# A change to a kernel

A Trainium2 kernel in raw Bass. Each change is traced through the code before it is run; then its result is given, and at the end why.

## The inputs

The reference program's inputs, by name, type and shape:

~~~text
x: float32 [8, 256, 256]
ctx_1024: float32 [8, 256, 256]
L0_xattn_Wq: float32 [256, 256]
L0_xattn_bq: float32 [256]
L0_xattn_Wk: float32 [256, 256]
L0_xattn_bk: float32 [256]
L0_xattn_Wv: float32 [256, 256]
L0_xattn_bv: float32 [256]
L0_xattn_Wo: float32 [256, 256]
L0_xattn_bo: float32 [256]
L0_ffn_router_w1: float32 [256, 128]
L0_ffn_router_w2: float32 [128, 16]
L0_ffn_w1: float32 [16, 256, 512]
L0_ffn_w2: float32 [16, 256, 512]
L0_ffn_w3: float32 [16, 512, 256]
L1_xattn_Wq: float32 [1024, 256]
L1_xattn_bq: float32 [1024]
L1_xattn_Wk: float32 [1024, 256]
L1_xattn_bk: float32 [1024]
L1_xattn_Wv: float32 [1024, 256]
L1_xattn_bv: float32 [1024]
L1_xattn_Wo: float32 [256, 1024]
L1_ffn_router_w: float32 [8, 256]
L1_ffn_w1: float32 [256, 3072]
L1_ffn_w2: float32 [3072, 256]
L2_ffn_ln_gamma: float32 [256]
L2_ffn_ln_beta: float32 [256]
L2_ffn_fc1_q: int32 [256, 1024]
L2_ffn_fc1_scales: float32 [2, 1024]
L2_ffn_fc1_bias: float32 [1024]
L2_ffn_fc2_q: int32 [1024, 256]
L2_ffn_fc2_scales: float32 [8, 256]
L2_ffn_fc2_bias: float32 [256]
L3_xattn_in_proj_weight: float32 [768, 256]
L3_xattn_in_proj_bias: float32 [768]
L3_xattn_out_proj_weight: float32 [256, 256]
L3_xattn_out_proj_bias: float32 [256]
L3_ffn_weight: float32 [256, 256]
L3_ffn_bias: float32 [256]
~~~

## The kernel

This version passes the check below. Parts that the changes do not touch are left out, as marked.

~~~python
from contextlib import ExitStack
import concourse.bass as bass
from concourse import mybir
P = 128
F32 = mybir.dt.float32
F32R = mybir.dt.float32r
I32 = mybir.dt.int32
U32 = mybir.dt.uint32
ALU = mybir.AluOpType
ACT = mybir.ActivationFunctionType
AX = mybir.AxisListType
B, S, D = 8, 256, 256
TILES = B * S // P
KC = D // P
TB = S // P
EPS = 1e-5
BANK = 512
def first(n):
    return isinstance(n, int) and n == 0
# ... lines 20 to 24 left out
def norm_stats(nc, dve, src, sem, buf, tile0, n, count, at=0):
    for j in range(n):
        last = nc.vector.bn_stats(buf.stats[:, at + j, :], src[:, tile0 + j, :])
# ... lines 28 to 31 left out
        last = nc.vector.bn_aggr(buf.mv[:, at + j, :], buf.stats[:, at + j, :])
# ... lines 33 to 35 left out
def norm_rstd(nc, pool, chip, sem, buf, n, count, at=0):
    pool.wait_ge(sem["veps"], count + 1)
    nc.gpsimd.tensor_tensor(buf.rstd[:, at:at + n], buf.veps[:, at:at + n], chip.minus_half[:, 0:n], ALU.pow).then_inc(sem["rstd"], 1)
def norm_apply(nc, dve, src, sem, buf, tile0, n, count, out, sem_out, at=0):
    dve.wait_ge(sem["rstd"], count + 1)
    for j in range(n):
        last = nc.vector.tensor_scalar(out[:, j, :], src[:, tile0 + j, :], buf.mv[:, at + j, 0:1], buf.rstd[:, at + j:at + j + 1],
                                       ALU.subtract, ALU.mult)
    last.then_inc(sem_out, 1)
def early_norms(nc):
    at = -(-nc.sbuf_base // 32) * 32
    buf, words = Bufs(), 0
# ... lines 48 to 63 left out
    buf.words = words
# ... lines 65 to 70 left out
    norm_apply(nc, dve, chip.x, sem, chip.early, g * GT, GT, g, chip.early.hn[:, g * GT:(g + 1) * GT, :], sem["hn"], g * GT)
# ... lines 72 to 85 left out
def norm_buffers(nc, ctx, stage, n):
    buf = Bufs()
    buf.stats = ctx.enter_context(nc.sbuf_tensor(f"{stage}_stats", [P, n, 6], F32))
    buf.mv = ctx.enter_context(nc.sbuf_tensor(f"{stage}_mv", [P, n, 2], F32))
    buf.veps = ctx.enter_context(nc.sbuf_tensor(f"{stage}_veps", [P, n], F32))
    buf.rstd = ctx.enter_context(nc.sbuf_tensor(f"{stage}_rstd", [P, n], F32))
    return buf
def wide_front(nc, chip, ctx, stage):
    p = Bufs()
    p.at = (nc.sbuf_usable_end - 3 * 4 * KC * S) // 32 * 32
# ... lines 96 to 101 stand in the diff
def head_attention(nc, chip, stage, w, prefetch, p):
    H, HD = 16, 64
    SCALE = HD ** -0.5
    E = H * HD
    NCH = E // P
    HPC = P // HD
    NU = NCH * TB
    NB = 2
    NPROB = 4
    NPB = 2
    LAG = 3
    CPR = BANK // S
    NKQ = NCH // CPR
    NV = TB * E // BANK
    STEP = {"hT": 6, ("k", 0): 7, ("q", 0): 8, ("k", 1): 10, ("q", 1): 11, ("v", 0): 12, ("k", 2): 13, ("v", 1): 14, ("q", 2): 15,
            ("k", 3): NU + 1, ("q", 3): NU + 2, ("v", 2): NU + LAG, ("v", 3): NU + LAG + 1}
    rounds = list(STEP)
    early = ["hT", ("q", 0)]
    FIRST_STEP = {("q", 1): 0, ("k", 2): 1, ("q", 2): 2, ("k", 3): 3, ("q", 3): 4}
# ... lines 121 to 129 stand in the diff
    def rows(h):
        return (slice(0, HD), slice(HD, P)) if h % 2 == 0 else (slice(HD, P), slice(0, HD))
    COPIES = {"k": 6, "q": 4}
    def rounds_at(s, b, more, delay=0):
# ... lines 134 to 141 stand in the diff
        def pb(name, shape):
            return ctx.enter_context(nc.psum_tensor(f"{stage}_{name}", shape, F32))
        nb = norm_buffers(nc, ctx, stage, TB)
        hn = sb("hn", [P, TB, D])
        hT_hi, hT_lo = sb("hT_hi", [P, KC, S], F32R), sb("hT_lo", [P, KC, S], F32R)
        ctxT, ctx_hi, ctx_lo = p.ctxT, p.ctx_hi, p.ctx_lo
        fresh = {what: [sb(f"{what}_fresh_{n}", [P, CPR, S], F32R) for n in ("hi", "lo")] for what in "kq"}
# ... lines 149 to 151 left out
        vb = sb("vb", [P, TB, E])
        prob = sb("prob", [P, NPROB, 2, S])
        probT = sb("probT", [P, 2, KC, 2, S])
        oT_hi = sb("oT_hi", [P, NCH, TB, P], F32R)
        oT_lo_late = sb("oT_lo", [P, NCH - w.oT_early, TB, P], F32R)
        nmax = sb("nmax", [P, NPROB, 2])
        rsum = sb("rsum", [P, NPROB, 2])
        rinv = sb("rinv", [P, NPROB, 2])
# ... lines 160 to 162 left out
        ps_p = [pb(f"proj{i}", [P, BANK]) for i in range(NPB)]
        ahead = dict(zip(p.rounds, (p.banks[i] for i in (2, 3, 4, 5, 0, 1))))
        assert nc.sbuf_base <= p.at
# ... lines 166 to 180 stand in the diff
            return ps_p[order(f).index(name) % NPB]
        def projected(f, name):
# ... lines 183 to 189 stand in the diff
            if name == "hT":
# ... lines 191 to 197 stand in the diff
        block = ctx.enter_context(nc.Block())
        @block.sync
        def _(sp):
            def context(f):
                if not first(f):
                    sp.wait_ge(sem["ctx_lo"], f)
                for kc in range(KC):
                    sp.dma_start(ctxT[:, kc, :], chip.ctxT_dram[kc * P:(kc + 1) * P, bass.ds(f * S, S)]).then_inc(sem["ctx"], 16)
# ... lines 206 to 209 left out
            def place(f, what, i, parts=("hi", "lo")):
                sp.wait_ge(sem[what + "_lo"], f * NCH + (i + 1) * CPR)
                hi, lo = fresh[what]
                for half in range(2):
                    own, other = rows(half)
                    heads = slice(2 * CPR * i + half, 2 * CPR * (i + 1), 2)
# ... lines 216 to 223 stand in the diff
                    if s == LAG + 2 and part is not None:
# ... lines 225 to 230 stand in the diff
            places(0, True)
            n = prefetch.beside(sp, sem["wload"])
            for b in range(1, B - 1):
# ... lines 234 to 240 stand in the diff
        def _(pe):
            def claim(f, name):
                r = order(f).index(name)
                if r >= NPB:
                    pe.wait_ge(*consumed(f, order(f)[r - NPB]))
                elif not first(f):
                    last_of_bank = order(f - 1)[r::NPB][-1]
                    pe.wait_ge(*consumed(f - 1, last_of_bank))
                    if r == OUT:
                        after(pe, sem["xadd"], f - 1)
                return ps_p[r % NPB]
            def front(f, name):
                if name == "hT":
                    pe.wait_ge(sem["hn"], f + 1)
                else:
                    if name == ("k", 0) or first(f) and name == ("k", 2):
                        pe.wait_ge(sem["ctx_lo"], f + 1)
                    if name == ("q", 0):
                        pe.wait_ge(sem["hT_lo"], f + 1)
                    W, W_hi, W_lo = weights[name[0]]
# ... lines 261 to 281 left out
            def scores(b, u):
# ... lines 283 to 286 left out
                after(pe, sem["prob"], b * NU + u + 1 - NB)
# ... lines 288 to 291 left out
                last.then_inc(sem["score"], 1)
            def transposes(b, u):
                pe.wait_ge(sem["probn"], b * NU + u + 1)
                after(pe, sem["probT"], b * NU + u - 1)
                for i in range(2):
                    for kc in range(KC):
                        last = nc.tensor.transpose(ps_T[u % 2][:, kc, i, :], prob[:, u % NPROB, i, kc * P:(kc + 1) * P], chip.ident[:, :])
# ... lines 299 to 305 stand in the diff
                after(pe, sem["oT_lo"], b * NCH + c - 1)
                for kc in range(KC):
                    for i in range(2):
                        at = (2 * c + i) * HD
                        last = nc.tensor.matmul(ps_o[c % 2][i * HD:(i + 1) * HD, :], vb[:, kc, at:at + HD], probT[:, c % 2, kc, i, :],
                                                start=(kc == 0), stop=(kc == KC - 1))
                last.then_inc(sem["pv"], 1)
            def output(b):
# ... lines 314 to 321 stand in the diff
                        passes = (oT_hi[:, c, qt, :], w.Wo_hi), (oT_hi[:, c, qt, :], w.Wo_lo), (oT_lo(c)[:, qt, :], w.Wo_hi)
                        for n, (o, wt) in enumerate(passes):
                            last = nc.tensor.matmul(ps_p[OUT][:, qt * D:(qt + 1) * D], o, wt[:, c, :],
                                                    start=(c == 0 and n == 0), stop=(c == NCH - 1 and n == len(passes) - 1))
                last.then_inc(sem["out"], 1)
            def batch(b, more):
                for s in range(NU):
                    scores(b, s)
                    if s >= LAG:
                        transposes(b, s - LAG)
                    elif not first(b):
                        transposes(b - 1, NU + s - LAG)
                    if s == OUT_STEP and not first(b):
                        output(b - 1)
                    if s > LAG and (s - LAG) % TB == 0:
                        weighted_values(b, (s - LAG) // TB - 1)
                    elif s <= LAG and (NU + s - LAG) % TB == 0 and not first(b):
                        weighted_values(b - 1, (NU + s - LAG) // TB - 1)
                    for name, f in rounds_at(s, b, more):
                        front(f, name)
            for name in early:
                front(0, name)
# ... lines 344 to 353 stand in the diff
                if u % TB == 0:
# ... lines 355 to 357 left out
        def _(dve):
            def context_low(f):
                dve.wait_ge(sem["ctx_hi"], f + 1)
                nc.vector.tensor_tensor(ctx_lo[:, :, :], ctxT[:, :, :], ctx_hi[:, :, :].bitcast(F32), ALU.subtract).then_inc(sem["ctx_lo"], 1)
            def hT_low(f):
                dve.wait_ge(sem["hT_hi"], f + 1)
                nc.vector.tensor_tensor(hT_lo[:, :, :], bank(f, "hT")[:, :].rearrange("p (k s) -> p k s", k=KC), hT_hi[:, :, :].bitcast(F32),
                                        ALU.subtract).then_inc(sem["hT_lo"], 1)
# ... lines 366 to 386 left out
                dve.wait_ge(sem["score"], b * NU + u + 1)
                nc.vector.tensor_reduce(nmax[:, u % NPROB, :], ps_score[u % NB][:, :, :], AX.X, ALU.max, negate=True).then_inc(sem["nmax"], 1)
            def normalise(b, u):
                dve.wait_ge(sem["prob"], b * NU + u + 1)
                nc.vector.reciprocal(rinv[:, u % NPROB, :], rsum[:, u % NPROB, :]).then_inc(sem["rinv"], 1)
                dve.wait_ge(sem["rinv"], b * NU + u + 1)
                for i in range(2):
                    last = nc.vector.tensor_scalar(prob[:, u % NPROB, i, :], prob[:, u % NPROB, i, :], rinv[:, u % NPROB, i:i + 1], None, ALU.mult)
                last.then_inc(sem["probn"], 1)
            def low_output(b, c):
                dve.wait_ge(sem["oT"], b * NCH + c + 1)
                nc.vector.scalar_tensor_tensor(oT_lo(c), ps_o[c % 2][:, :].rearrange("p (q s) -> p q s", q=TB), w.bv[:, c:c + 1], oT_hi[:, c, :, :].bitcast(F32),
                                               ALU.add, ALU.subtract).then_inc(sem["oT_lo"], 1)
# ... lines 400 to 402 left out
                nc.vector.tensor_tensor(xt, xt, ps_p[OUT][:, :].rearrange("p (j d) -> p j d", j=TB), ALU.add).then_inc(sem["xadd"], 1)
            def batch(b, more):
                for s in range(NU):
                    largest(b, s)
                    for name, f in rounds_at(s, b, more, delay=1):
                        read_round(f, name)
                    if s >= 1:
                        normalise(b, s - 1)
                    elif not first(b):
                        normalise(b - 1, NU - 1)
                    if s > LAG + 1 and (s - 1 - LAG) % TB == 0:
                        low_output(b, (s - 1 - LAG) // TB - 1)
                    elif s <= LAG + 1 and (NU + s - 1 - LAG) % TB == 0 and not first(b):
                        low_output(b - 1, (NU + s - 1 - LAG) // TB - 1)
                    if more and s == 0:
                        if first(b):
                            for back in chip.x_back[1:]:
                                dve.wait_ge(back, 16)
                        norm_stats(nc, dve, chip.x, sem, nb, (b + 1) * TB, TB, b + 1)
                    if more and s == 2:
                        norm_apply(nc, dve, chip.x, sem, nb, (b + 1) * TB, TB, b + 1, hn, sem["hn"])
                    if s == OUT_STEP + 1 and not first(b):
                        add(b - 1)
                    if not more and s == NU - 3:
                        for what in "kq":
                            dve.wait_ge(*placed(B - 1, what, NKQ - 1))
                        early_stats(nc, dve, chip, e_sem, 0)
                    if not more and s == NU - 1:
                        early_apply(nc, dve, chip, e_sem, 0)
                    if more and s == CTX_STEP:
                        context_low(b + 1)
            dve.wait_ge(chip.x_back[0], 16)
            norm_stats(nc, dve, chip.x, sem, nb, 0, TB, 0)
            read_round(0, ("k", 0))
# ... lines 437 to 446 stand in the diff
                    low_output(B - 1, (s - 1 - LAG) // TB - 1)
                if s == NU + 1:
# ... lines 449 to 455 left out
        def _(act):
# ... lines 457 to 463 stand in the diff
                nc.scalar.copy(hT_hi[:, :, :], bank(f, "hT")[:, :].rearrange("p (k s) -> p k s", k=KC)).then_inc(sem["hT_hi"], 1)
            def high_part(what, f, c):
                act.wait_ge(*projected(f, (what, c // CPR)))
                ps, o = bank(f, (what, c // CPR)), c % CPR
                if o == 0:
                    if c > 0:
                        act.wait_ge(*placed(f, what, c // CPR - 1))
# ... lines 471 to 481 left out
                act.wait_ge(sem["nmax"], b * NU + u + 1)
# ... lines 483 to 485 left out
                last.then_inc(sem["prob"], 1)
            def keep_probT(b, u):
                c, hh, qt = unit(u)
                act.wait_ge(sem["T"], b * NU + u + 1)
                if qt == 0:
                    after(act, sem["pv"], b * NCH + c - 1)
                nc.scalar.copy(probT[:, c % 2, :, :, qt * P:(qt + 1) * P], ps_T[u % 2][:, :, :, :]).then_inc(sem["probT"], 1)
            def keep_output(b, c):
                act.wait_ge(sem["pv"], b * NCH + c + 1)
                nc.scalar.activation(oT_hi[:, c, :, :], ps_o[c % 2][:, :].rearrange("p (q s) -> p q s", q=TB), ACT.Identity,
                                     bias=w.bv[:, c:c + 1]).then_inc(sem["oT"], 1)
            def batch(b, more):
                for s in range(NU):
                    for name, f in rounds_at(s, b, more, delay=1):
                        read_round(f, name)
                    if s >= LAG:
                        keep_probT(b, s - LAG)
                    elif not first(b):
                        keep_probT(b - 1, NU + s - LAG)
                    exponentials(b, s)
                    if s > LAG and (s - LAG) % TB == 0:
                        keep_output(b, (s - LAG) // TB - 1)
                    elif s <= LAG and (NU + s - LAG) % TB == 0 and not first(b):
                        keep_output(b - 1, (NU + s - LAG) // TB - 1)
                    if more and s == CTX_STEP:
                        context_high(b + 1)
# ... lines 512 to 516 left out
            def place_first_queries():
                act.wait_ge(sem["q_hi"], CPR)
                for half in range(2):
                    own, other = rows(half)
                    act.dma_start(q2[own, slice(half, 2 * CPR, 2), :].bitcast(F32),
                                  fresh["q"][0][own, :, :].bitcast(F32)).then_inc(placed(0, "q", 0)[0], 16)
            def keep_first_v(i):
                act.wait_ge(*projected(0, ("v", i)))
                half, j = divmod(i, TB)
# ... lines 526 to 530 left out
            for i in range(1, NV):
                keep_first_v(i)
            read_round(0, ("q", 0))
# ... lines 534 to 543 stand in the diff
                if u % TB == 0:
                    keep_output(B - 1, u // TB - 1)
        @block.gpsimd
        def _(pool):
            chip.sems.clear_last_stage(nc)
            norm_rstd(nc, pool, chip, sem, nb, TB, 0)
            norm_rstd(nc, pool, chip, sem, nb, TB, 1)
# ... lines 551 to 557 stand in the diff
def narrow_head_attention(nc, chip, stage, w, prefetch, late=(), x_rest=(), linear=None, out=None, start=(), ready=None):
    H, HD = 16, 16
    SCALE = HD ** -0.5
    E = H * HD
    NCH = E // P
    NPAIR = H // 2
    NT = B * NPAIR
    PPU = 4
# ... lines 566 to 570 left out
    RING = 4
    NPT = 4
    NO = 4
    NV = 3
    NPROJ = 3
    LAG = 7
    HALF = 64
    K1, K2 = 3 * HD, 3 * HD + 2
    STRIP = 2 * HD
# ... lines 580 to 595 left out
    BLOCK, TOP, TINY = 32, 7.5, 1e-30
# ... lines 597 to 620 left out
        def sb(name, shape, dt=F32):
            return ctx.enter_context(nc.sbuf_tensor(f"{stage}_{name}", shape, dt))
# ... lines 623 to 630 left out
            hn = sb("hn", [P, TB, D])
            hT_hi, hT_lo = sb("hT_hi", [P, KC, S], F32R), sb("hT_lo", [P, KC, S], F32R)
            ctxT = sb("ctxT", [P, KC, S])
            ctx_hi, ctx_lo = sb("ctx_hi", [P, KC, S], F32R), sb("ctx_lo", [P, KC, S], F32R)
# ... lines 635 to 639 left out
        vb = sb("vb", [P, NV, TB, H, STRIP])
        probT = sb("probT", [P, NPT, 2, KC, S])
        osb = sb("osb", [P, NO, S])
        on = sb("on", [P, 2, TB, P])
        oT = sb("oT", [P, NCH, TB, P])
        nmax = sb("nmax", [P, 2, TB, 2 * PPU])
        m_hi, m_lo = (sb(n, [2 * PPU, 2, S], F32R) for n in ("m_hi", "m_lo"))
        rinv = sb("rinv", [P, 2, 2 * TB * PPU])
# ... lines 648 to 662 left out
        sem = {**stage_semaphores(nc, chip, stage, " ".join(name for name in names.split() if name not in made)), **made}
        l_sem = {name: sem["l_" + name] for name in "stats aggr veps rstd hn".split()} if linear else None
        e_sem = {name: sem["e_" + name] for name in "stats aggr veps rstd hn".split()} if start else None
        projected = {"hT": "hTp", "q": "qp", "k": "kp", "v": "vp", "mT": "mTp", "OT": "OTp", "BT": "BTp", "out": "outp", "XT": "XTp", "lin": "linp"}
        consumed = {"hT": "hT_lo", "q": "q_lo", "k": "k_lo", "v": "vb", "mT": "m_lo", "OT": "on", "BT": "oT", "out": "xadd", "XT": "kept", "lin": "l_xadd"}
# ... lines 668 to 678 left out
                after(sp, sem["ctx_lo"], f)
                for kc in range(KC):
                    sp.dma_start(ctxT[:, kc, :], chip.ctxT_dram[kc * P:(kc + 1) * P, f * S:(f + 1) * S]).then_inc(sem["ctx"], 16)
# ... lines 682 to 729 left out
                    pe.wait_ge(sem["hn"], n + 1)
# ... lines 731 to 736 left out
                        pe.wait_ge(sem["W_lo"], "kqv".index(kind) + 1)
# ... lines 738 to 741 left out
                        pe.wait_ge(sem["ctx_lo"], n + 1)
# ... lines 743 to 751 left out
                    pe.wait_ge(sem["nmax"], 2 * PPU * (n + 1))
# ... lines 753 to 761 left out
                    pe.wait_ge(sem["on"], n + 1)
# ... lines 763 to 776 left out
                        pe.wait_ge(sem["late"], 16 * len(late))
                    pe.wait_ge(sem["oT"], NCH * (n + 1))
# ... lines 779 to 791 left out
                        pe.wait_ge(sem["nmax"], 2 * (T - 1) + i + 1)
# ... lines 793 to 810 left out
                    last_s.then_inc(sem["score"], 1)
# ... lines 812 to 816 left out
                    pe.wait_ge(sem["vb"], f + 1)
# ... lines 818 to 823 left out
                last.then_inc(sem["pv"], 1)
# ... lines 825 to 836 left out
                dve.wait_ge(sem["W_hi"], "kqv".index(kind) + 1)
                if kind == "q":
                    nc.vector.tensor_scalar(w.bq, w.bq, SCALE, None, ALU.mult).then_inc(sem["bq"], 1)
                    nc.vector.scalar_tensor_tensor(lo, W, SCALE, hi[:, :, :].bitcast(F32), ALU.mult, ALU.subtract).then_inc(sem["W_lo"], 1)
                else:
                    nc.vector.tensor_tensor(lo, W, hi[:, :, :].bitcast(F32), ALU.subtract).then_inc(sem["W_lo"], 1)
            def hT_low(f):
                dve.wait_ge(sem["hT_hi"], f + 1)
                nc.vector.tensor_tensor(hT_lo[:, :, :], bank("hT", f)[:, :].rearrange("p (k s) -> p k s", k=KC),
                                        hT_hi[:, :, :].bitcast(F32), ALU.subtract).then_inc(sem["hT_lo"], 1)
# ... lines 847 to 1172 left out
def expert_choice_ffn(nc, chip, stage, w, prefetch, heads, p):
    E, CAP, FF = 16, 64, 512
    RH = 128
    NF = FF // P
    SLOTS = B * CAP // P
    SN = SLOTS * P
# ... lines 1179 to 1181 left out
    with ExitStack() as ctx:
        def sb(name, shape, dt=F32):
            return ctx.enter_context(nc.sbuf_tensor(f"{stage}_{name}", shape, dt))
# ... lines 1185 to 1191 left out
        prob = sb("prob", [P, S])
        nmax = sb("nmax", [P, 1])
        rsum = sb("rsum", [P, 1])
        rinv = sb("rinv", [P, 1])
# ... lines 1196 to 1204 left out
        rows = hn[:, 0:2 * SLOTS, :].rearrange("p (q s) d -> p q s d", q=2)
        z = hn[:, 2 * SLOTS:4 * SLOTS, :].rearrange("p (q s) d -> p q s d", q=2)
        rowsT_hi, rowsT_lo = (sb(f"rowsT_{n}", [P, KC, SN], F32R) for n in ("hi", "lo"))
        gate = sb("gate", [P, 2, SN])
        y = sb("y", [P, 2, SN])
        y_hi = sb("y_hi", [P, NF, SN], F32R)
# ... lines 1211 to 1232 stand in the diff
                sp.dma_start(chip.h_rows.rearrange("(t p) d -> p t d", p=P)[:, g * GT:(g + 1) * GT, :],
                             hn[:, g * GT:(g + 1) * GT, :]).then_inc(sem["saved"], 16)
            sp.dma_start(chip.x_rows.rearrange("(t p) d -> p t d", p=P), chip.x[:, :, :]).then_inc(sem["x_saved"], 16)
            def load(e):
# ... lines 1237 to 1242 stand in the diff
            for kc in range(KC):
                sp.dma_start(p.ctxT[:, kc, :], chip.ctxT_dram[kc * P:(kc + 1) * P, 0:S]).then_inc(p.sem["ctx"], 16)
            sp.wait_ge(sem["saved"], 16 * GROUPS)
            sp.wait_ge(sem["added"], GATHERS * (E - 1))
# ... lines 1247 to 1250 left out
        def _(pe):
# ... lines 1252 to 1324 left out
                    logits(g - 2)
# ... lines 1326 to 1333 stand in the diff
                pair_of(i, True)
            pair_of(E // 2 - 1, False)
# ... lines 1336 to 1342 stand in the diff
                    for n, (c, W, kc) in enumerate(passes):
                        last = nc.tensor.matmul(ps[:, :], c[:, kc, j * P:(j + 1) * P], W[:, kc, half * BANK:(half + 1) * BANK],
                                                start=(n == 0), stop=(n == len(passes) - 1))
                else:
                    passes = [(W, c, kc) for W, c in ((W_hi, p.ctx_hi), (W_hi, p.ctx_lo), (W_lo, p.ctx_hi)) for kc in range(KC)]
# ... lines 1348 to 1357 left out
        def _(dve):
# ... lines 1359 to 1392 left out
            def low_weights(e, q, n):
                dve.wait_ge(sem["W_hi"], 3 * e + n + 1)
                nc.vector.tensor_tensor(matrix(W_lo[q], n), matrix(w.raw, n), matrix(W_hi[q], n).bitcast(F32), ALU.subtract).then_inc(sem["W_lo"], 1)
# ... lines 1396 to 1427 left out
            def heads_low(n):
                what, kc = HEAD_PIECES[n]
                W, W_hi, W_lo = (m[:, kc, :] for m in heads[what])
                dve.wait_ge(sem["heads_hi"], n + 1)
                if what == "q":
                    nc.vector.scalar_tensor_tensor(W_lo, W, heads["scale"], W_hi.bitcast(F32), ALU.mult, ALU.subtract).then_inc(sem["heads_lo"], 1)
                else:
                    nc.vector.tensor_tensor(W_lo, W, W_hi.bitcast(F32), ALU.subtract).then_inc(sem["heads_lo"], 1)
            def pair_of(i, more):
                for q in range(2):
# ... lines 1438 to 1442 left out
                    if more:
                        dve.wait_ge(sem["rows_due"], 3 + 2 * e)
                        nc.vector.tensor_copy(next_token[:, q, :], token[:, :, bass.ds(e + 2, 1)].rearrange("p s e -> p (s e)"))
                    if last_expert:
                        context_low()
# ... lines 1448 to 1461 stand in the diff
            pair_of(0, True)
            with dve.Fori(1, E // 2 - 1) as i:
# ... lines 1464 to 1466 left out
        def _(act):
# ... lines 1468 to 1497 left out
                high(e, NF - 1)
# ... lines 1499 to 1505 stand in the diff
            def context_high():
                act.wait_ge(p.sem["ctx"], 16 * KC)
                nc.scalar.copy(p.ctx_hi[:, :, :], p.ctxT[:, :, :]).then_inc(p.sem["ctx_hi"], 1)
# ... lines 1509 to 1525 left out
                high_weights(0, 0, g - 1)
# ... lines 1527 to 1532 stand in the diff
                pair_of(i, True)
            pair_of(E // 2 - 1, False)
        @block.gpsimd
        def _(pool):
# ... lines 1537 to 1549 left out
            def pair_of(i, more):
                for q in range(2):
# ... lines 1552 to 1559 left out
                    pool.wait_ge(sem["rows_due"], done)
                    if more:
                        gather(q)
                    after(pool, sem["added"], GATHERS * e)
# ... lines 1564 to 1571 stand in the diff
            rows_of(scatter_row, 0).then_inc(sem["rows_due"], 1)
            pool.wait_ge(sem["rows_due"], 3)
            pool.wait_ge(sem["saved"], 16 * GROUPS)
            gather(0)
            gather(1)
            pool.wait_ge(sem["x_saved"], 16)
# ... lines 1578 to 1581 left out
        def sb(name, shape, dt=F32):
            return ctx.enter_context(nc.sbuf_tensor(f"{stage}_{name}", shape, dt))
# ... lines 1584 to 1794 left out
GT = 4
GN = GT * P
GROUPS = TILES // GT
def quantised_front(nc, chip, ctx, stage, w):
    q = Bufs()
    F = 1024
    NF = F // P
    def sb(name, shape, dt=F32):
        return ctx.enter_context(nc.sbuf_tensor(f"{stage}_{name}", shape, dt))
# ... lines 1804 to 1830 left out
    def low_weights(dve, n):
        dve.wait_ge(sem["W_hi"], n + 1)
        nc.vector.tensor_tensor(q.W_lo[n][:, :, :], q.W[n][:, :, :], q.W_hi[n][:, :, :].bitcast(F32), ALU.subtract).then_inc(sem["W_lo"], 1)
# ... lines 1834 to 1860 left out
def narrow_front(nc, chip, stage, w, even, even_parts, odd_parts):
    p = Bufs()
    E, NCH, RING, PPU, HD, HALF = D, D // P, 4, 4, 16, 64
# ... lines 1864 to 1985 left out
        def sb(name, shape, dt=F32):
            return ctx.enter_context(nc.sbuf_tensor(f"{stage}_{name}", shape, dt))
# ... lines 1988 to 2166 left out
        def sb(name, shape, dt=F32):
            return ctx.enter_context(nc.sbuf_tensor(f"{stage}_{name}", shape, dt))
# ... lines 2169 to 2348 left out
            def low_weights(n):
                dve.wait_ge(sem["W_hi"], n + 1)
                raw, hi, lo = piece(n)
                nc.vector.tensor_tensor(lo, raw, hi.bitcast(F32), ALU.subtract).then_inc(sem["W_lo"], 1)
# ... lines 2353 to 2554 left out
def load_heads(a, prefix, E, at, parts, high=None):
# ... lines 2556 to 2566 left out
    narrow = E == D
# ... lines 2568 to 2571 left out
    if not narrow:
# ... lines 2573 to 2576 left out
        w.oT_lo = [bare[:, i:i + D].rearrange("p (q s) -> p q s", q=TB) for i in (*range(0, E, D), E + 32)]
        w.oT_early = len(w.oT_lo)
    rows = lambda name: a[prefix + name].rearrange("(k p) e -> p k e", p=P)
# ... lines 2580 to 2587 stand in the diff
            sp.dma_start(dst, src).then_inc(sem, 16)
        sp.wait_ge(sem, 16 * len(dmas))
    return w, fetch
def load_quantised(a, at, parts):
# ... lines 2592 to 2599 left out
    def fetch(sp, sem, dmas):
        for dst, src in dmas:
            sp.dma_start(dst, src).then_inc(sem, 16)
        return len(dmas)
# ... lines 2604 to 2609 left out
def load_choice(a, at, parts):
    w = Weights()
    FF = 512
    words = 3 * KC * FF
    w.raw = at[:, 0:words]
    w.low = [parts[:, (1 + q) * words:(2 + q) * words] for q in range(2)]
    w.high = parts[:, 3 * words:4 * words]
# ... lines 2617 to 2628 stand in the diff
    NF = a["L1_W1"].shape[1] // P
    w.W1_hi = high[:, 0:KC * NF * P].rearrange("p (k f) -> p k f", k=KC)
# ... lines 2631 to 2636 left out
    def fetch(sp, sem, dmas):
        for dst, src in dmas:
            sp.dma_start(dst, src).then_inc(sem, 16)
        return len(dmas)
# ... lines 2641 to 2655 left out
    def fetch(sp, sem):
        sp.dma_start(w.W, a["L3_W"].rearrange("(o p) d -> p o d", p=P)).then_inc(sem, 16)
        sp.dma_start(w.bias, a["L3_bias"].partition_broadcast(P)).then_inc(sem, 16)
        return 2
    return w, fetch
def build(nc, a, out):
    with ExitStack() as ctx:
        def sb(name, shape, dt=F32):
            return ctx.enter_context(nc.sbuf_tensor(name, shape, dt))
# ... lines 2665 to 2674 left out
        chip.pair_rows = nc.dram_tensor("pair_rows", (2 * B * S + P, D), F32).ap()
        chip.y_rows = nc.dram_tensor("y_rows", (2 * B * S + (2 * TILES + 7) * P, D), F32).ap()
# ... lines 2677 to 2694 left out
        def fetch_pairs(queue, f):
            for i in range(2):
                half = chip.y_rows[i * B * S:(i + 1) * B * S, :].rearrange("(t p) d -> p t d", p=P)
                queue.dma_start(chip.pair_out[:, i, f * TB:(f + 1) * TB, :], half[:, f * TB:(f + 1) * TB, :]).then_inc(chip.y_back[f], 16)
        chip.fetch_pairs = fetch_pairs
        w1, fetch1 = load_choice(a, area_odd, odd_parts)
# ... lines 2701 to 2703 left out
        w0, fetch0 = load_heads(a, "L0_", 256, area_even, even_parts)
        w2, fetch2 = load_heads(a, "L1_", 1024, area_even, even_parts, odd_parts)
        w6, fetch6 = load_heads(a, "L3_", 256, area_even, even_parts)
        chip.stage_base = nc.sbuf_base
        x_tiles = a["x"].rearrange("(t p) d -> p t d", p=P)
# ... lines 2709 to 2720 stand in the diff
                  lambda: quantised_ffn(nc, chip, "f5", w5, fetch6, front5(), front6()),
                  lambda: narrow_head_attention(nc, chip, "a6", w6, fetch7, linear=w7, out=out, ready=front6())]
        ahead = []
        behind, between = [], ExitStack()
        def front2():
            if not behind:
                behind.append(wide_front(nc, chip, between, "a2f"))
            return behind[0]
# ... lines 2729 to 2798 left out
~~~

## The check

Each version is built for the chip and then run in the instruction-level simulator with its race detector on. The run must end, and the outputs must be finite and agree with the reference within bounds. A version can fail by a data race, a semaphore race, a deadlock, NaN or inf, wrong values, a read of memory that it has not written, or a refusal by the build. The simulator fills memory that was never written with NaN and refuses most reads of bytes that still belong to an earlier tile.

## Change 1, to the kernel above

~~~diff
--- before.py
+++ after.py
@@ -96,6 +96,10 @@
     p.ctxT, p.ctx_hi, p.ctx_lo = (nc.alloc_sbuf_tensor_at(f"{stage}_{name}", [P, KC, S], dt, offset=p.at + 4 * KC * S * i)
                                   for i, (name, dt) in enumerate((("ctxT", F32), ("ctx_hi", F32R), ("ctx_lo", F32R))))
     p.sem = {name: nc.alloc_semaphore(name=f"{stage}_{name}") for name in "ctx ctx_hi ctx_lo ahead".split()}
+    p.v_slots = 8
+    p.sem.update({f"v_stored{i}": nc.alloc_semaphore(name=f"{stage}_v_stored{i}") for i in range(p.v_slots)})
+    p.staged = range(1, 5)
+    p.v_dram = nc.dram_tensor(f"{stage}_values", (len(p.staged) * P, TB * 4 * D), F32).ap()
     p.rounds = [("k", 0), ("v", 0), ("v", 1), ("k", 1), ("v", 2), ("v", 3)]
     p.banks = [ctx.enter_context(nc.psum_tensor(f"{stage}_bank{i}", [P, BANK], F32)) for i in range(6)]
     return p
@@ -121,9 +125,12 @@
     first_rounds = early + list(FIRST_STEP)
     OUT_STEP = LAG + 2
     CTX_STEP = LAG + 3
+    VALUES_STEP = LAG + NCH + 1
     OUT = len(rounds) % NPB
-    PER = [len(rounds[k::NPB]) for k in range(NPB)]
-    FEWER = [len(rounds[k::NPB]) - len(first_rounds[k::NPB]) for k in range(NPB)]
+    without_v = [name for name in rounds if name[0] != "v"]
+    SPLIT_V = [f for f in range(B) if f not in p.staged]
+    def order(f):
+        return first_rounds if f == 0 else without_v if f in p.staged else rounds
     def unit(u):
         c, qt = divmod(u, TB)
         return c, (2 * c, 2 * c + 1), qt
@@ -134,8 +141,8 @@
         if first(b):
             own = [name for name in first_rounds if name in FIRST_STEP and FIRST_STEP[name] + delay == s]
         else:
-            own = [name for name in rounds if STEP[name] + delay == NU + s]
-        return [(name, b) for name in own] + [(name, b + 1) for name in rounds if more and STEP[name] + delay == s]
+            own = [name for name in order(b) if STEP[name] + delay == NU + s]
+        return [(name, b) for name in own] + [(name, b + 1) for name in (order(b + 1) if more else ()) if STEP[name] + delay == s]
     with ExitStack() as ctx:
         def sb(name, shape, dt=F32):
             return ctx.enter_context(nc.sbuf_tensor(f"{stage}_{name}", shape, dt))
@@ -166,15 +173,13 @@
         sb("first_context", [P, (nc.sbuf_usable_end - nc.sbuf_base) // 4 - 8])
         sem = stage_semaphores(nc, chip, stage,
                    "stats aggr veps rstd hn zeros proj0 proj1 out hT_hi hT_lo k_hi k_lo "
-                   "q_hi q_lo vb score nmax prob rinv probn T probT pv oT oT_lo Wo_hi Wo_lo xadd wload x x_rest "
+                   "q_hi q_lo vb v_back score nmax prob rinv probn T probT pv oT oT_lo Wo_hi Wo_lo xadd wload x x_rest "
                    "k_placed0 k_placed1 k_placed2 k_placed3 q_placed0 q_placed1 q_placed2 q_placed3 e_stats e_aggr e_veps e_rstd e_hn")
         chip.sems.this_stage += p.sem.values()
         sem.update(p.sem)
         e_sem = {name: sem["e_" + name] for name in "stats aggr veps rstd hn".split()}
         weights = {"k": (w.WkT, w.Wk_hi, w.Wk_lo), "q": (w.WqT, w.Wq_hi, w.Wq_lo), "v": (w.WvT, w.Wv_hi, w.Wv_lo)}
         proj = (sem["proj0"], sem["proj1"])
-        def order(f):
-            return first_rounds if first(f) else rounds
         def bank(f, name):
             if first(f) and name in ahead:
                 return ahead[name]
@@ -183,7 +188,7 @@
             if first(f) and name in ahead:
                 return sem["ahead"], p.rounds.index(name) + 1
             r = order(f).index(name)
-            return proj[r % NPB], f * PER[r % NPB] + r // NPB + 1 - (0 if first(f) else FEWER[r % NPB])
+            return proj[r % NPB], sum(len(order(g)[r % NPB::NPB]) for g in range(f)) + r // NPB + 1
         def placed(f, what, i):
             return sem[f"{what}_placed{i}"], 16 * COPIES[what] * (f + 1)
         def consumed(f, name):
@@ -191,7 +196,7 @@
                 return sem["hT_lo"], f + 1
             what, i = name
             if what == "v":
-                return sem["vb"], f * NV + i + 1
+                return sem["vb"], SPLIT_V.index(f) * NV + i + 1
             return sem[what + "_lo"], f * NCH + (i + 1) * CPR
         def oT_lo(c):
             return w.oT_lo[c] if c < w.oT_early else oT_lo_late[:, c - w.oT_early, :, :]
@@ -216,8 +221,17 @@
                     copies = [(k_hi, own, hi), (k_hi, other, hi), (k_lo, own, lo)] if what == "k" else [(q2, own, hi), (q2, other, lo)]
                     for to, at, part in copies if len(parts) == 2 else copies[1:]:
                         sp.dma_start(to[at, heads, :].bitcast(F32), part[own, :, :].bitcast(F32)).then_inc(placed(f, what, i)[0], 16)
+            def fetch_values(f, half):
+                sp.wait_ge(sem["pv"], (f - 1) * NCH + (half + 1) * NCH // 2)
+                values = p.v_dram[p.staged.index(f) * P:(p.staged.index(f) + 1) * P, :].rearrange("p (j e) -> p j e", j=TB)
+                at = slice(half * BANK, (half + 1) * BANK)
+                sp.dma_start(vb[:, :, at], values[:, :, at]).then_inc(sem["v_back"], 16)
             def places(b, more, part=None):
                 for s in range(NU):
+                    if s == VALUES_STEP and b + 1 in p.staged:
+                        fetch_values(b + 1, 0)
+                    if s == LAG + 1 and b in p.staged:
+                        fetch_values(b, 1)
                     for name, f in rounds_at(s, b, more, delay=1):
                         if name != "hT" and name[0] != "v":
                             place(f, *name)
@@ -225,6 +239,8 @@
                         prefetch.part(sp, sem["wload"], part)
                     if s == CTX_STEP and b + 2 < B:
                         context(b + 2)
+            for i in range(p.v_slots):
+                sp.wait_ge(p.sem[f"v_stored{i}"], 16 * (NV * len(p.staged) // p.v_slots))
             place(0, "k", 0)
             place(0, "q", 0, parts=("lo",))
             place(0, "k", 1)
@@ -234,7 +250,7 @@
                 places(b, True, b - 1 if b - 1 < prefetch.early_parts else None)
             n += prefetch.early_parts
             places(B - 1, False)
-            sp.wait_ge(sem["vb"], B * NV)
+            sp.wait_ge(sem["vb"], len(SPLIT_V) * NV)
             n += prefetch.behind(sp, sem["wload"])
             sp.wait_ge(sem["wload"], 16 * n)
         @block.tensor
@@ -299,7 +315,11 @@
                 last.then_inc(sem["T"], 1)
             def weighted_values(b, c):
                 if c % (NCH // 2) == 0:
-                    pe.wait_ge(sem["vb"], b * NV + (1 if c == 0 else 2) * TB)
+                    halves = 1 if c == 0 else 2
+                    if b in p.staged:
+                        pe.wait_ge(sem["v_back"], 16 * (2 * p.staged.index(b) + halves))
+                    else:
+                        pe.wait_ge(sem["vb"], SPLIT_V.index(b) * NV + halves * TB)
                 if first(b) and c == 1:
                     pe.wait_ge(*consumed(0, ("k", 1)))
                 pe.wait_ge(sem["probT"], b * NU + TB * (c + 1))
@@ -314,8 +334,8 @@
                 pe.wait_ge(sem["oT_lo"], (b + 1) * NCH)
                 if first(b):
                     pe.wait_ge(sem["Wo_lo"], 1)
-                held = rounds[OUT::NPB][-1]
-                pe.wait_ge(*consumed(b + 1 if not isinstance(b, int) or b < B - 1 else b, held))
+                of = min(b + 1, B - 1)
+                pe.wait_ge(*consumed(of, order(of)[OUT::NPB][-1]))
                 after(pe, sem["xadd"], b)
                 for qt in range(TB):
                     for c in range(NCH):
@@ -344,10 +364,8 @@
             pe.wait_ge(sem["zeros"], 2)
             pe.wait_ge(sem["vb"], NV)
             pe.wait_ge(*consumed(0, ("k", 0)))
-            batch(0, True)
-            with pe.Fori(1, B - 1) as b:
-                batch(b, True)
-            batch(B - 1, False)
+            for b in range(B):
+                batch(b, b + 1 < B)
             for u in range(NU - LAG, NU + 1):
                 if u < NU:
                     transposes(B - 1, u)
@@ -437,10 +455,8 @@
             norm_apply(nc, dve, chip.x, sem, nb, 0, TB, 0, hn, sem["hn"])
             for name in [*early, ("k", 1)]:
                 read_round(0, name)
-            batch(0, True)
-            with dve.Fori(1, B - 1) as b:
-                batch(b, True)
-            batch(B - 1, False)
+            for b in range(B):
+                batch(b, b + 1 < B)
             normalise(B - 1, NU - 1)
             for s in range(NU, NU + LAG + 2):
                 if (s - 1 - LAG) % TB == 0:
@@ -457,7 +473,7 @@
             def context_high(f):
                 act.wait_ge(sem["ctx"], 16 * KC * (f + 1))
                 if not first(f):
-                    act.wait_ge(*projected(f - 1, ("v", NV - 1)))
+                    act.wait_ge(*projected(f - 1, ("v", NV - 1) if f > 1 and f - 1 not in p.staged else ("k", NKQ - 1)))
                 nc.scalar.copy(ctx_hi[:, :, :], ctxT[:, :, :]).then_inc(sem["ctx_hi"], 1)
             def hT_high(f):
                 act.wait_ge(*projected(f, "hT"))
@@ -534,10 +550,8 @@
             place_first_queries()
             zeros(1)
             read_round(0, ("k", 1))
-            batch(0, True)
-            with act.Fori(1, B - 1) as b:
-                batch(b, True)
-            batch(B - 1, False)
+            for b in range(B):
+                batch(b, b + 1 < B)
             for u in range(NU - LAG, NU + 1):
                 if u < NU:
                     keep_probT(B - 1, u)
@@ -551,7 +565,7 @@
             nc.gpsimd.tensor_copy(w.Wo_hi, w.WoT).then_inc(sem["Wo_hi"], 1)
             pool.wait_ge(sem["Wo_hi"], 1)
             nc.gpsimd.tensor_tensor(w.Wo_lo, w.WoT, w.Wo_hi.bitcast(F32), ALU.subtract).then_inc(sem["Wo_lo"], 1)
-            with pool.Fori(2, B) as f:
+            for f in range(2, B):
                 norm_rstd(nc, pool, chip, sem, nb, TB, f)
             for g in range(chip.early_groups):
                 early_rstd(nc, pool, chip, e_sem, g)
@@ -1211,22 +1225,33 @@
         y_lo = sb("y_lo", [P, NF, SN], F32R)
         W_hi = [w.high, sb("W_hi", [P, 3 * KC * FF], F32R)[:, :]]
         W_lo = w.low
+        Wv_hi = sb("Wv_hi", [P, KC, 4 * D], F32R)
+        split = lambda words: words.rearrange("p (k s) -> p k s", k=KC)
+        raw_context = [split(area[:, 0:2, :].rearrange("p i s -> p (i s)")[:, h * KC * S:(h + 1) * KC * S]) for area in (gate, y) for h in range(2)]
+        context_hi, context_lo = ([split(area[:, n, :]) for n in range(NF)] for area in (y_hi, y_lo))
+        V_SLOTS, V_BANKS, V_BEFORE = p.v_slots, 4, 10
+        values = [(f, half, t) for f in p.staged for half in range(2) for t in range(TB)]
+        staging = hT[:, :, :].rearrange("p k t -> p (k t)")
         ps_T, ps_gate, ps_value = p.banks[0:2], p.banks[2:4], p.banks[4:6]
         ps_z = [pb(f"z{i}", [P, 2, D]) for i in range(2)]
         ps_hidden, ps_logit, ps_slot = ps_gate[0], ps_z[0], ps_T[0]
         sem = stage_semaphores(nc, chip, stage,
                    "stats aggr veps rstd hn hTp hT hidden routerT logit top next nmax exp slotp slot "
-                   "saved x_saved heads_hi heads_lo rows_due gathered0 gathered1 rowsTp rowsT up gate y y_hi y_lo rowsT_lo W_hi W_lo down weighted added wload raw")
+                   "saved x_saved v_context v_hi v_context_hi v_lo v_context_lo v_ready v_kept heads_hi heads_lo rows_due gathered0 gathered1 rowsTp rowsT up gate y y_hi y_lo rowsT_lo W_hi W_lo down weighted added wload raw")
         gathered = (sem["gathered0"], sem["gathered1"])
         def matrix(words, n):
             return words[:, n * KC * FF:(n + 1) * KC * FF].rearrange("p (k f) -> p k f", k=(KC, KC, NF)[n])
         def three(a_hi, a_lo, b_hi, b_lo):
             return (a_hi, b_hi), (a_hi, b_lo), (a_lo, b_hi)
         ahead = [p.banks[i] for i in (2, 3, 4, 5, 0, 1)]
-        HEAD_PIECES = [(what, kc) for what in "kvq" for kc in range(KC)]
+        HEAD_PIECES = [(what, kc) for what in "kqv" for kc in range(KC)]
         block = ctx.enter_context(nc.Block(no_gpsimd_drain=True))
+        v_banks = [ps_value[0], ps_value[1], ps_gate[1], ps_z[1][:, :, :].rearrange("p i d -> p (i d)")]
         @block.sync
         def _(sp):
+            for n, f in enumerate(p.staged):
+                for kc in range(KC):
+                    sp.dma_start(raw_context[n][:, kc, :], chip.ctxT_dram[kc * P:(kc + 1) * P, f * S:(f + 1) * S]).then_inc(sem["v_context"], 16)
             for g in range(GROUPS):
                 if g >= E_G:
                     sp.wait_ge(sem["hn"], g - E_G + 1)
@@ -1237,6 +1262,12 @@
                 sp.wait_ge(sem["W_lo"], 3 * e)
                 sp.dma_start(w.raw, chip.experts_dram[bass.ds(e * P, P), :]).then_inc(sem["raw"], 16)
             load(1)
+            for n, (f, half, t) in enumerate(values):
+                sp.wait_ge(sem["v_kept"], n + 1)
+                rows_of_batch = slice(p.staged.index(f) * P, (p.staged.index(f) + 1) * P)
+                at = t * 4 * D + half * BANK
+                slot = n % V_SLOTS
+                sp.dma_start(p.v_dram[rows_of_batch, at:at + BANK], staging[:, slot * BANK:(slot + 1) * BANK]).then_inc(p.sem[f"v_stored{slot}"], 16)
             prefetch(sp, sem["wload"])
             with sp.Fori(2, E) as e:
                 load(e)
@@ -1326,8 +1357,28 @@
             hidden(GROUPS - 1)
             logits(GROUPS - 2)
             logits(GROUPS - 1)
+            def value_round(n):
+                f, half, t = values[n]
+                h = p.staged.index(f)
+                if n == 0:
+                    pe.wait_ge(sem["v_lo"], KC)
+                pe.wait_ge(sem["v_context_lo"], h + 1)
+                if n >= V_BANKS:
+                    pe.wait_ge(sem["v_kept"], n - V_BANKS + 1)
+                _, _, Wv_lo = heads["v"]
+                hi, lo = context_hi[h], context_lo[h]
+                passes = [(c, W, kc) for c, W in ((hi, Wv_hi), (hi, Wv_lo), (lo, Wv_hi)) for kc in range(KC)]
+                for i, (c, W, kc) in enumerate(passes):
+                    last = nc.tensor.matmul(v_banks[n % V_BANKS][:, :], c[:, kc, t * P:(t + 1) * P], W[:, kc, half * BANK:(half + 1) * BANK],
+                                            start=(i == 0), stop=(i == len(passes) - 1))
+                last.then_inc(sem["v_ready"], 1)
+            for n in range(V_BEFORE):
+                value_round(n)
             transpose_slots()
+            for n in range(V_BEFORE, len(values)):
+                value_round(n)
             pe.wait_ge(sem["slot"], 4)
+            pe.wait_ge(sem["v_kept"], len(values))
             transpose_rows(0, 0, 0)
             pair_of(0, True)
             with pe.Fori(1, E // 2 - 1) as i:
@@ -1336,7 +1387,10 @@
             def round_ahead(name, ps):
                 what, i = name
                 W, W_hi, W_lo = heads[what]
-                pe.wait_ge(sem["heads_lo"], KC * (1 + "kv".index(what)))
+                if what == "k":
+                    pe.wait_ge(sem["heads_lo"], KC)
+                else:
+                    W_hi = Wv_hi
                 if what == "v":
                     half, j = divmod(i, TB)
                     passes = [(c, W, kc) for c, W in ((p.ctx_hi, W_hi), (p.ctx_hi, W_lo), (p.ctx_lo, W_hi)) for kc in range(KC)]
@@ -1448,14 +1502,20 @@
                         heads_low(3)
                     weigh(e, q, last_expert)
                 if not more:
-                    heads_low(4)
-                    heads_low(5)
                     nc.vector.tensor_scalar(heads["bq"], heads["bq"], heads["scale"], None, ALU.mult).then_inc(sem["heads_lo"], 1)
-                    dve.wait_ge(sem["heads_lo"], len(HEAD_PIECES) + 1)
+                    dve.wait_ge(sem["heads_lo"], 2 * KC + 1)
             for g in range(E_G, GROUPS):
                 norm_stats(nc, dve, chip.x, sem, nb, g * GT, GT, g - E_G, g * GT)
                 norm_apply(nc, dve, chip.x, sem, nb, g * GT, GT, g - E_G, hn[:, g * GT:(g + 1) * GT, :], sem["hn"], g * GT)
-            for n in range(3):
+            _, _, Wv_lo = heads["v"]
+            for kc in range(KC):
+                dve.wait_ge(sem["v_hi"], kc + 1)
+                nc.vector.tensor_tensor(Wv_lo[:, kc, :], heads["v"][0][:, kc, :], Wv_hi[:, kc, :].bitcast(F32), ALU.subtract).then_inc(sem["v_lo"], 1)
+            low_weights(0, 0, 0)
+            for n in range(len(p.staged)):
+                dve.wait_ge(sem["v_context_hi"], n + 1)
+                nc.vector.tensor_tensor(context_lo[n], raw_context[n], context_hi[n].bitcast(F32), ALU.subtract).then_inc(sem["v_context_lo"], 1)
+            for n in range(1, 3):
                 low_weights(0, 0, n)
             choose()
             low_rows(0)
@@ -1499,7 +1559,9 @@
             def heads_high(n):
                 what, kc = HEAD_PIECES[n]
                 W, W_hi, W_lo = (m[:, kc, :] for m in heads[what])
-                if what == "q":
+                if what == "v":
+                    nc.scalar.copy(W_hi, Wv_hi[:, kc, :].bitcast(F32)).then_inc(sem["heads_hi"], 1)
+                elif what == "q":
                     nc.scalar.activation(W_hi, W, ACT.Copy, scale=heads["scale"]).then_inc(sem["heads_hi"], 1)
                 else:
                     nc.scalar.copy(W_hi, W).then_inc(sem["heads_hi"], 1)
@@ -1527,6 +1589,12 @@
             keep_hidden(GROUPS - 1)
             act.wait_ge(sem["nmax"], 1)
             nc.scalar.activation(prob[:, :], ps_logit[:, 0, :], ACT.Exp, bias=nmax[:, :], accum_out=rsum[:, :]).then_inc(sem["exp"], 1)
+            for n in range(len(values)):
+                act.wait_ge(sem["v_ready"], n + 1)
+                slot = n % V_SLOTS
+                if n >= V_SLOTS:
+                    act.wait_ge(p.sem[f"v_stored{slot}"], 16 * (n // V_SLOTS))
+                nc.scalar.copy(staging[:, slot * BANK:(slot + 1) * BANK], v_banks[n % V_BANKS][:, :]).then_inc(sem["v_kept"], 1)
             keep_rows(0)
             pair_of(0, True)
             with act.Fori(1, E // 2 - 1) as i:
@@ -1564,8 +1632,14 @@
                     if more or q == 0:
                         rows_of(scatter_row, 1 - q).then_inc(sem["rows_due"], 1)
                     scatter(q, not more and q == 1)
+            for kc in range(KC):
+                nc.gpsimd.tensor_copy(Wv_hi[:, kc, :], heads["v"][0][:, kc, :]).then_inc(sem["v_hi"], 1)
             for g in range(E_G, GROUPS):
                 norm_rstd(nc, pool, chip, sem, nb, GT, g - E_G, g * GT)
+            pool.wait_ge(sem["v_context"], 16 * KC * len(p.staged))
+            pool.wait_ge(sem["hn"], GROUPS - E_G)
+            for n in range(len(p.staged)):
+                nc.gpsimd.tensor_copy(context_hi[n], raw_context[n]).then_inc(sem["v_context_hi"], 1)
             pool.wait_ge(sem["next"], 1)
             rows_of(gather_row, 0).then_inc(sem["rows_due"], 1)
             rows_of(gather_row, 1).then_inc(sem["rows_due"], 1)
@@ -2580,8 +2654,9 @@
     w.late = [(w.WoT, rows("WoT")), (w.bv, a[prefix + "bv"])]
     if w.bo is not None:
         w.late.append((w.bo, a[prefix + "bo"].partition_broadcast(P)))
+    w.values = (w.WvT, rows("WvT"))
     def fetch(sp, sem, late=True):
-        dmas = [(w.WqT, rows("WqT")), (w.WkT, rows("WkT")), (w.WvT, rows("WvT")), (w.bq, a[prefix + "bq"]), (w.bk, a[prefix + "bk"])]
+        dmas = [(w.WqT, rows("WqT")), (w.WkT, rows("WkT")), *([w.values] if narrow else []), (w.bq, a[prefix + "bq"]), (w.bk, a[prefix + "bk"])]
         if late:
             dmas += w.late
         for dst, src in dmas:
@@ -2617,12 +2692,12 @@
     at = at[:, 4 * words:]
     w.router1 = at[:, 0:KC * P].rearrange("p (k f) -> p k f", k=KC)
     w.router2, w.first_row = at[:, KC * P:KC * P + 240], at[:, KC * P + 240:KC * P + 244].bitcast(U32)
-    def fetch(sp, sem):
+    def fetch(sp, sem, also=()):
         dmas = [(w.router1, a["L0_router1"].rearrange("(k p) f -> p k f", p=P)), (w.router2, a["L0_router2"]), (w.first_row, a["first_row"])]
         dmas.append((w.raw, a["L0_experts"][0:P, :]))
-        for dst, src in dmas:
+        for dst, src in [*dmas, *also]:
             sp.dma_start(dst, src).then_inc(sem, 16)
-        return len(dmas)
+        return len(dmas) + len(also)
     return w, fetch
 def load_top2(a, at, parts, high):
     w = Weights()
@@ -2709,12 +2784,12 @@
         rows = lambda name: a["L0_" + name].rearrange("(k p) e -> p k e", p=P)
         start = [("k_raw", w0.WkT, rows("WkT")), ("k_raw", w0.bk, a["L0_bk"]), ("x_first", chip.x[:, 0:TB, :], x_tiles[:, 0:TB, :]),
                  ("q_raw", w0.WqT, rows("WqT")), ("ident", chip.ident[:, :], a["ident"]), ("q_raw", w0.bq, a["L0_bq"]), ("v_raw", w0.WvT, rows("WvT"))]
-        stages = [lambda: narrow_head_attention(nc, chip, "a0", w0, fetch1, w0.late, [(chip.x[:, TB:2 * TB, :], x_tiles[:, TB:2 * TB, :]),
+        stages = [lambda: narrow_head_attention(nc, chip, "a0", w0, lambda sp, sem: fetch1(sp, sem, [w2.values]), w0.late, [(chip.x[:, TB:2 * TB, :], x_tiles[:, TB:2 * TB, :]),
                                                                                                (chip.x[:, 2 * TB:, :], x_tiles[:, 2 * TB:, :])],
                                                 start=start),
                   lambda: expert_choice_ffn(nc, chip, "f1", w1, fetch2, {"k": (w2.WkT, w2.Wk_hi, w2.Wk_lo), "q": (w2.WqT, w2.Wq_hi, w2.Wq_lo),
                                                                          "v": (w2.WvT, w2.Wv_hi, w2.Wv_lo), "bq": w2.bq, "scale": 64 ** -0.5,
-                                                                         "loads": 16 * (5 + len(w2.late))}, front2()),
+                                                                         "loads": 16 * (4 + len(w2.late))}, front2()),
                   lambda: (head_attention(nc, chip, "a2", w2, fetch3, front2()), between.close()),
                   lambda: top2_experts(nc, chip, "f3", w3, fetch3),
                   lambda: context_attention(nc, chip, "a4", prefetch5, w5, front5()),
~~~

### Trace

1. Hunks in order.
- wide_front: semaphores `v_stored0..7`, `p.staged` = 1..4, DRAM `v_dram` (512 x 2048).
- head_attention: `order(f)` drops v rounds for f = 1..4; `rounds_at`, `projected`, `consumed` follow it; new semaphore `v_back`.
- sync: `fetch_values` writes `vb` by DMA; waits on `v_stored`; the final `vb` wait changes.
- tensor: `weighted_values` waits on `v_back` or `vb`; `output` picks another held round; the loops unroll on PE, DVE, ACT and Pool.
- ACT: `context_high` waits on another projection.
- expert_choice_ffn: `Wv_hi`, context views over `gate`, `y`, `y_hi`, `y_lo`, staging over `hT`, four PSUM banks, new semaphores, `HEAD_PIECES` "kqv".
- sync loads four contexts and stores 16 pieces; PE, ACT, DVE and Pool gain value work.
- loaders: w2.WvT is fetched during a0; `loads` becomes 4 + late.

2. Shapes. SLOTS = 8*64/128 = 4 and SN = 512. `gate` and `y` hold 1024 words each, so two halves of KC*S = 512 words each give four raw contexts. `y_hi` and `y_lo` have NF = 4 rows of 512 words, one context each. `values` has 4*2*2 = 16 entries; the last DRAM column is 1024+512+512 = 2048. These fit. The full sizes of `hT` and of the new SBUF layout are left out; `Wv_hi` costs 8 KiB, and no total can be formed.

3. Loader counts. Wide fetch now has WqT, WkT, bq, bk plus late, matching `16 * (4 + len(w2.late))`. `fetch1` returns `len(dmas) + len(also)`. The address of w2.WvT against w0's words is in left-out lines.

4. Does f1 deadlock? Pool makes `v_hi` 1, 2 and the norms, then waits `v_context` 16*2*4 = 128 from eight DMAs, and `hn`. DVE makes `hn` first, then waits `v_hi`, then `v_context_hi`. PE runs rounds 0..9, then `transpose_slots`, then 10..15. ACT does `prob` before its values loop, so `choose` on DVE gets `exp` before ACT waits for `v_ready` 11. The sync queue passes `load(1)` after `W_lo` 3, which DVE gives before `choose`. No cycle appears in the printed lines.

5. PSUM banks in f1. Round n >= 4 waits `v_kept` n-3, the copy out of the same bank. PE waits `v_kept` 16 before the pair loop. Both operands are F32R, and PSUM reads are by ACT. This closes. The ACT copy into staging slot n%8 waits `v_stored` 16 for n = 8..15, one semaphore per slot, and store n+8 follows `v_kept` n+9. Each slot semaphore has only one DMA in flight.

6. The second stores, n = 8..15, are not awaited in any changed f1 line. The first wait for 32 is on the sync queue in a2. Could an a2 write to reused SBUF meet the staging read? Other a2 engines take no such wait in the printed lines. Whether the stage boundary orders DMA completion and where `hT` lies are not shown, so this remains a possible data race.

7. Heads. Pieces 0,1 are k, 2,3 q, 4,5 v. `heads_low(0..3)` plus the bq increment gives 5, and DVE waits 2*KC+1 = 5. The v round reads `Wv_hi` in SBUF and the low part made under `v_lo`. The call times of `heads_high` against the expert weights are partly left out.

8. Round order in a2. `first_rounds` has 7 names, `without_v` 9, `rounds` 13. For f = 1, bank 0 starts from 4 and bank 1 from 3, as the new sum gives. OUT = 1. For staged f, the last round on bank 1 is index 7, ("k", 3), at step NU+1; `output(b-1)` at s = 5 waits for it through `order(of)[OUT::NPB][-1]`. For b = 7, `of` = 7 and the held round is ("v", 2). `SPLIT_V` = [0,5,6,7], and the final `vb` wait is 16. The counts agree.

9. Overwrite of `vb`. `fetch_values(f, 0)` waits `pv` (f-1)*8+4: the columns 0:512 serve c = 0..3 of batch f-1. `fetch_values(f, 1)` waits (f-1)*8+8. The old readers are finished in each case, so the bytes are free.

10. Which increments can meet the `v_back` waits? Both halves of all four batches use `.then_inc(sem["v_back"], 16)`. For f = 1:
- half 0 is issued in batch 0 at s = VALUES_STEP = 12, after `pv` >= 4;
- half 1 is issued in batch 1 at s = LAG+1 = 4, after `pv` >= 8;
- PE first waits `v_back` >= 16 in `weighted_values(1, 0)`, at s = 5 of batch 1.
Does anything make half 0 complete before half 1 is issued? `pv` = 8 comes from c = 7 of batch 0, which reads values guarded by `vb`, not `v_back`. The sync queue itself never waits on `v_back`. So by these waits alone both DMAs may be in flight, 32 increments pending, while PE waits for 16.

11. Does the same issuing queue order them? The Trainium skill's DMA page states that completion is not FIFO per issuing engine, and that two in-flight DMAs sharing a semaphore let the later one's early engine completions fill the earlier one's count. If nothing else orders them, PE could pass `v_back` >= 16 with part of half 0 missing, then read `vb` columns 0:512. The elapsed time makes that unlikely in time but does not by itself order it.

12. The next pair repeats the pattern. `fetch_values(2, 0)` needs `pv` >= 12, which is c = 3 of batch 1. PE waits `v_back` >= 32 only at c = 4, after that increment. By these waits alone half 1 of batch 1 and half 0 of batch 2 can both be pending, and the wait for 32 raises the same question. For f = 4 the first half needs `pv` >= 28, and PE's wait for the previous second half again comes only after c = 3. The pattern is present in each staged batch.

13. Does another wait rescue it? `context` uses a shared `ctx`, but PE/ACT wait for all 32 of a batch, and the next issue waits `ctx_lo`. The placed copies use four semaphores per kind. `context` gives no edge from the first `v_back` DMA to the second.

14. Ranking. The step 6 exposure is earlier in time but depends on unseen boundary behaviour. The `v_back` fault seems to follow from printed lines on every schedule: a wait for 16 may be met by increments of two different DMAs, if no left-out line orders them. The forecast is a semaphore race at the staged values' first use in a2.

Verdict before the run: it fails with a semaphore race (chance of passing: 20 in 100).

### Result

The version passed the check. It also gave the right result on a Trainium2 chip.

## Why change 1 passed

A near version failed with a semaphore race:

~~~text
SemaphoreRace: Activation (I-5411) waits for semaphore $191 a2f_v_stored >= 16, which can be met by SP (I-3730) (incremented it to 16) and also by SP (I-3744) (incremented it to 128): on hardware the wait may pass after either.
~~~

From that version to this one (the hunks that bear on the fault; one other is left out):

~~~diff
--- before.py
+++ after.py
@@ -96,5 +96,7 @@
     p.ctxT, p.ctx_hi, p.ctx_lo = (nc.alloc_sbuf_tensor_at(f"{stage}_{name}", [P, KC, S], dt, offset=p.at + 4 * KC * S * i)
                                   for i, (name, dt) in enumerate((("ctxT", F32), ("ctx_hi", F32R), ("ctx_lo", F32R))))
-    p.sem = {name: nc.alloc_semaphore(name=f"{stage}_{name}") for name in "ctx ctx_hi ctx_lo ahead v_stored".split()}
+    p.sem = {name: nc.alloc_semaphore(name=f"{stage}_{name}") for name in "ctx ctx_hi ctx_lo ahead".split()}
+    p.v_slots = 8
+    p.sem.update({f"v_stored{i}": nc.alloc_semaphore(name=f"{stage}_v_stored{i}") for i in range(p.v_slots)})
     p.staged = range(1, 5)
     p.v_dram = nc.dram_tensor(f"{stage}_values", (len(p.staged) * P, TB * 4 * D), F32).ap()
@@ -238,5 +240,6 @@
                     if s == CTX_STEP and b + 2 < B:
                         context(b + 2)
-            sp.wait_ge(p.sem["v_stored"], 16 * NV * len(p.staged))
+            for i in range(p.v_slots):
+                sp.wait_ge(p.sem[f"v_stored{i}"], 16 * (NV * len(p.staged) // p.v_slots))
             place(0, "k", 0)
             place(0, "q", 0, parts=("lo",))
@@ -1265,5 +1268,5 @@
                 at = t * 4 * D + half * BANK
                 slot = n % V_SLOTS
-                sp.dma_start(p.v_dram[rows_of_batch, at:at + BANK], staging[:, slot * BANK:(slot + 1) * BANK]).then_inc(p.sem["v_stored"], 16)
+                sp.dma_start(p.v_dram[rows_of_batch, at:at + BANK], staging[:, slot * BANK:(slot + 1) * BANK]).then_inc(p.sem[f"v_stored{slot}"], 16)
             prefetch(sp, sem["wload"])
             with sp.Fori(2, E) as e:
@@ -1589,7 +1592,7 @@
             for n in range(len(values)):
                 act.wait_ge(sem["v_ready"], n + 1)
+                slot = n % V_SLOTS
                 if n >= V_SLOTS:
-                    act.wait_ge(p.sem["v_stored"], 16 * (n - V_SLOTS + 1))
-                slot = n % V_SLOTS
+                    act.wait_ge(p.sem[f"v_stored{slot}"], 16 * (n // V_SLOTS))
                 nc.scalar.copy(staging[:, slot * BANK:(slot + 1) * BANK], v_banks[n % V_BANKS][:, :]).then_inc(sem["v_kept"], 1)
             keep_rows(0)
~~~

The place most easily broken is the reuse of the eight staging slots in f1. At n = 8 the ACT copy overwrites slot 0, so store 0 must have finished reading it. Stores 0 to 7 can all be pending by then, since store 8 needs `v_kept` 9, which that copy gives.

The near version counted them on one semaphore. Its wait `16 * (n - V_SLOTS + 1)` is 16 at n = 8. The message says the increment to 16 (I-3730) or to 128 (I-3744) can meet it. These fit stores 0 and 7, since 8 * 16 = 128. The DMA page of the Trainium skill warns of the same: completion is not FIFO per issuing engine, and two in-flight DMAs on one semaphore can fill each other's partial count, so it advises one semaphore per in-flight slot.

Here `.then_inc(p.sem[f"v_stored{slot}"], 16)` gives each slot its own count, and ACT waits for `16 * (n // V_SLOTS)`, which is 16. The slot's next store waits for `v_kept` n+9, behind that wait, so one store per semaphore is in flight. The a2 waits for 32 are full totals.

`v_back` gave no report and the chip result was right.

The trace in hindsight. Step 14 went wrong. It took the `v_back` pair of steps 10 to 12 as a failure "on every schedule", although step 11 had called an early pass unlikely in time. The passing version contains that pair, so the second half's increment was not reported as able to meet the wait for 16.

What was assumed is that the placed copies give no edge between the two `v_back` DMAs. The printed code shows a wide gap: half 0 of batch 1 is issued at s = 12 of batch 0, while half 1 needs `pv` 8, given at s = 3 of batch 1, just before PE waits at s = 5. That favours a right result; the gap itself is not an ordering.

Step 5 was correct and closed the risk that the near version failed on. Step 13 is loose: ACT alone waits on `ctx`, for the full 32. The possible race of step 6 was not reported in this version either; what orders it is not settled by the run.

To carry over. When DMA stores from a ring of staging slots are awaited before slot reuse, check that every store a wait does not count is ordered after that wait or after the stores it counts; one semaphore per slot with at most one store in flight gives this. Where two DMAs still share a count, separate a hazard that the skill page describes from a failure certain on every schedule.
